# Winograd pairs rescheduled to (3, 6, 9, 12, 14), their four products added straight from PSUM into the residual, and away units re-split between ScalarE and VectorE

A Trainium2 kernel in raw Bass, reviewed for correctness before it was run.

## The reference

~~~python
import numpy as np
import jax
import jax.numpy as jnp
def _softmax(x, axis=-1):
    return jax.nn.softmax(x, axis=axis)
def _gelu(x):
    return jax.nn.gelu(x, approximate=True)
def _silu(x):
    return jax.nn.silu(x)
def _sigmoid(x):
    return jax.nn.sigmoid(x)
def _layernorm(x, axis=-1, eps=1e-05):
    m = jnp.mean(x, axis=axis, keepdims=True)
    v = jnp.var(x, axis=axis, keepdims=True)
    return (x - m) / jnp.sqrt(v + eps)
def _scatter_add(tgt, idx, src, axis=0):
    return tgt.at[idx].add(src)
def _segment_sum(src, seg, n):
    return jax.ops.segment_sum(src, seg, n)
kernel_name = 'mk_conv_preact_d1_conv_nchw256_r4_00f009'
def setup_inputs(seed: int=0):
    np.random.seed(seed)
    _w = jnp.asarray
    def _rec_inputs():
        import jax
        import jax.numpy as jnp
        _gk = jax.random.key(seed)
        x = -0.0002091 + 1 * jax.random.normal(jax.random.fold_in(_gk, 1), (32, 64, 56, 56), jnp.float32)
        return x
    x = _rec_inputs()
    def _L0_conv_setup():
        import jax, jax.numpy as jnp
        import numpy as np
        BOUND = 1.0
        key = jax.random.key(seed)
        kx, kw = jax.random.split(key)
        x = jax.random.normal(kx, (32, 64, 56, 56), dtype=jnp.float32)
        fan_in = 64 * 3 * 3
        fan_out = 64 * 3 * 3
        std = 2.0 * np.sqrt(2.0 / (fan_in + fan_out))
        W = jax.random.normal(kw, (64, 64, 3, 3), dtype=jnp.float32) * std
        return {'x': x, 'W': W}
    _L0_conv_all = _L0_conv_setup()
    _L0_conv_in = {k: v for k, v in _L0_conv_all.items() if k in ('W',)}
    del _L0_conv_all
    return {'x': x, 'L0_conv_W': _L0_conv_in['W']}
def reference(x, L0_conv_W):
    import jax
    import jax.numpy as jnp
    def _L0_conv_ref(x, W):
        import jax, jax.numpy as jnp
        import numpy as np
        BOUND = 1.0
        cw = jnp.clip(W, -BOUND, BOUND)
        bw = cw + jax.lax.stop_gradient(jnp.sign(W) - cw)
        out = jax.lax.conv_general_dilated(x, bw, window_strides=(1, 1), padding=((1, 1), (1, 1)), dimension_numbers=('NCHW', 'OIHW', 'NCHW'))
        return out
    def _gn(v, G=32, eps=1e-05):
        B_, C_, H_, W_ = v.shape
        g = v.reshape(B_, G, C_ // G, H_, W_)
        m = jnp.mean(g, axis=(2, 3, 4), keepdims=True)
        s = jnp.var(g, axis=(2, 3, 4), keepdims=True)
        return ((g - m) / jnp.sqrt(s + eps)).reshape(v.shape)
    def _ln_c(v, eps=1e-06):
        m = jnp.mean(v, axis=1, keepdims=True)
        s = jnp.var(v, axis=1, keepdims=True)
        return (v - m) / jnp.sqrt(s + eps)
    def _ln_t(v, eps=1e-05):
        m = jnp.mean(v, axis=-1, keepdims=True)
        s = jnp.var(v, axis=-1, keepdims=True)
        return (v - m) / jnp.sqrt(s + eps)
    def _to_tokens(v):
        B_, C_, H_, W_ = v.shape
        return v.reshape(B_, C_, H_ * W_).transpose(0, 2, 1)
    def _from_tokens(t, like):
        B_, C_, H_, W_ = like.shape
        return t.transpose(0, 2, 1).reshape(B_, C_, H_, W_)
    x = x + _L0_conv_ref(_gn(x), L0_conv_W)
    return x
_drawn_inputs = setup_inputs
def setup_inputs(seed=0):
    import zlib
    import numpy as np
    out = dict(_drawn_inputs(seed))
    spreads = {}
    factors = {}
    for name, (base, spread) in spreads.items():
        noise = np.random.default_rng([zlib.crc32(name.encode()), seed]).standard_normal(out[name].shape)
        drawn = base * np.exp(spread * noise) if base else spread * noise
        out[name] = jnp.asarray(drawn.astype(out[name].dtype))
    for name, factor in factors.items():
        out[name] = (out[name] * factor).astype(out[name].dtype)
    return out
~~~

## The kernel before

This version passed the check below.

~~~python
from contextlib import ExitStack
from dataclasses import dataclass
import concourse.bass as bass
from concourse import mybir
F32 = mybir.dt.float32
F16 = mybir.dt.float16
ALU = mybir.AluOpType
ACT = mybir.ActivationFunctionType
GROUPS = 32
EPS = 1e-5
SCALE = 2.0 ** 9
QUARTER = 0.25 / SCALE ** 2
XRING = 8
HRING = 3
NRING = 2
AHEAD = 4
WARM_UP = 11
KEEP_WARM = 7
WINOGRAD = (2, 5, 8, 11, 14)
LOW, HIGH, ALL = slice(0, 64), slice(64, 128), slice(0, 128)
@dataclass(frozen=True)
class Block:
    pair: int
    unit: int
    bank: int
    away: bool
    first: int
    rows: int
    product: int | None = None
    @property
    def halfway(self):
        return 9 if self.product is None else 3
def conv_preact_kernel(nc: bass.Bass, x: bass.AP, w: bass.AP, out: bass.AP):
    B, C, H, W = x.shape
    CO, _, KH, KW = w.shape
    assert 2 * C == 128 and CO == C and C // GROUPS == 2 and KH == KW == 3 and H == W == 56 and B % 2 == 0
    assert (C // GROUPS) * H * W * SCALE ** 2 < 65504.0 ** 2
    HW = H * W
    TAPS = KH * KW
    BR = 7
    BN = BR * W
    STAT = 448
    NSTAT = HW // STAT
    NP = B // 2
    LAST = NP - 1
    WROW, WROWS = 25, 18
    WPAIRS = WROWS // 2
    WN = WPAIRS * W
    def home_units(k):
        if k == LAST:
            return [[(0, 7), (14, 7)], [(28, 7), (42, 4)], [(50, 3)]]
        if k in WINOGRAD:
            return [[(WROW + WROWS, 7), (WROW + WROWS + 7, 6)], [2, 1], [0, 3]]
        return [[(0, 7), (14, 7)], [(28, 7), (42, 7)]]
    def away_units(k):
        if k == LAST:
            return [[(7, 7), (21, 7)], [(35, 7), (46, 4)], [(53, 3)]]
        if k in WINOGRAD:
            return [[(0, 8), (8, 8)], [(16, 9)]]
        return [[(7, 7), (21, 7)], [(35, 7), (49, 7)]]
    def home_before(k):
        return sum(len(home_units(i)) for i in range(k))
    def away_before(k):
        return sum(len(away_units(i)) for i in range(k))
    def home_blocks_before(k, i=0):
        return (sum(len(u) for j in range(k) for u in home_units(j))
                + sum(len(u) for u in home_units(k)[:i]) if k < NP else sum(len(u) for j in range(k) for u in home_units(j)))
    def away_blocks_before(k, i=0):
        return (sum(len(u) for j in range(k) for u in away_units(j))
                + sum(len(u) for u in away_units(k)[:i]) if k < NP else sum(len(u) for j in range(k) for u in away_units(j)))
    def blocks_of(k, away):
        out = []
        for i, unit in enumerate(away_units(k) if away else home_units(k)):
            u = (away_before(k) if away else home_before(k)) + i
            for j, what in enumerate(unit):
                bank = 2 * (u % 2) + j + (4 if away else 0)
                if isinstance(what, int):
                    out.append(Block(k, u, bank, away, WROW, WROWS, what))
                else:
                    out.append(Block(k, u, bank, away, *what))
        return out
    def by_scalar(k, i):
        return k != LAST and (i == 1 or k in WINOGRAD)
    AWAY = [(k, i) for k in range(NP) for i in range(len(away_units(k)))]
    def moves_before(u):
        return sum(by_scalar(*AWAY[v]) for v in range(u))
    def aways_before(u):
        return sum(0 if by_scalar(k, i) else len(away_units(k)[i]) if k == LAST and i else 1 for k, i in AWAY[:u])
    def winograd_before(k):
        return sum(p < k for p in WINOGRAD)
    def chunks(k):
        if k < 2:
            return [(0, 15), (15, 29), (29, 43), (43, 56)]
        if k in WINOGRAD:
            return [(0, 26), (42, 56)]
        return [(0, 29), (29, 56)]
    def chunks_before(k):
        return sum(len(chunks(i)) for i in range(k))
    SHARED = 8
    PIECES = [(0, 16), (16, 32), (32, 48), (48, 56)]
    NPIECE = len(PIECES)
    with ExitStack() as ctx:
        def sb(name, shape, dt):
            return ctx.enter_context(nc.sbuf_tensor(name, shape, dt))
        def sem(name):
            return ctx.enter_context(nc.semaphore(name))
        xbuf = sb("xbuf", [128, XRING, HW], F32)
        xnorm = sb("xnorm", [128, NRING, HW], F32)
        halves = sb("halves", [128, HRING, 2, HW], F16)
        moved = sb("moved", [128, 2, 2 * 8 * W], F32)
        lines = sb("lines", [128, 4 * WN], F32)
        line_halves = sb("line_halves", [128, 2, 4 * WN], F16)
        sums_norm = sb("sums_norm", [128, WN], F32)
        turns = sb("turns", [128, 2, WN], F32)
        crossings = sb("crossings", [128, 2, WN], F32)
        w_products = sb("w_products", [128, 4, KW, CO], F16)
        w_outer = sb("w_outer", [128, KW, CO], F16)
        w_raw = sb("w_raw", [CO, C * TAPS], F32)
        w_sign = sb("w_sign", [CO, C * TAPS], F16)
        w_taps = sb("w_taps", [128, KH, KW, CO], F16)
        ident = sb("ident", [CO, CO], F16)
        filler = sb("filler", [128, 448], F16)
        stats = sb("stats", [128, 2 * NSTAT, 6], F32)
        own = sb("own", [128, 2], F32)
        var, std, inv, dev, eps, warm = [sb(name, [128, 1], F32)
                                         for name in ("var", "std", "inv", "dev", "eps", "warm")]
        coef = sb("coef", [128, XRING, 3], F32)
        psum = ctx.enter_context(nc.psum_tensor("psum", [128, 8, 512], F32))
        loaded = [[sem(f"loaded{s}_{p}") for p in range(NPIECE)] for s in range(XRING)]
        stored = [sem(f"stored{s}") for s in range(XRING)]
        w_loaded = sem("w_loaded")
        w_signed = sem("w_signed")
        ident_step = sem("ident_step")
        filler_ready = sem("filler_ready")
        eps_ready = sem("eps_ready")
        w_turned = sem("w_turned")
        w_ready = sem("w_ready")
        blocks_ready = sem("blocks_ready")
        coef_step = sem("coef_step")
        var_ready = sem("var_ready")
        std_ready = sem("std_ready")
        coef_ready = sem("coef_ready")
        xnorm_early = sem("xnorm_early")
        hi_early = sem("hi_early")
        lo_early = sem("lo_early")
        xnorm_ready = sem("xnorm_ready")
        hi_ready = sem("hi_ready")
        lo_ready = sem("lo_ready")
        lines_made = sem("lines_made")
        line_hi_ready = sem("line_hi_ready")
        line_lo_ready = sem("line_lo_ready")
        sums_norm_ready = sem("sums_norm_ready")
        sums_lo_ready = sem("sums_lo_ready")
        outer_ready = sem("outer_ready")
        products_ready = sem("products_ready")
        turned = sem("turned")
        crossed = sem("crossed")
        home_conv = sem("home_conv")
        away_conv = sem("away_conv")
        home_done = sem("home_done")
        away_done = sem("away_done")
        move_done = sem("move_done")
        add_done = sem("add_done")
        def at(t, a, b):
            return t[:, a * W:b * W]
        def both(t, k):
            return t[2 * k:2 * k + 2].rearrange("b c h w -> (b c) (h w)")
        block = ctx.enter_context(nc.Block())
        ORDER = sorted(range(TAPS), key=lambda t: (abs(t // KW - 1), abs(t % KW - 1)))
        TAP_ROWS = [1, 0, 2]
        DIFF, STEP, SUM = slice(0, 2 * WN), slice(2 * WN, 3 * WN), slice(3 * WN, 4 * WN)
        def landed(k):
            return 16 * (k // XRING + 1)
        def start_load(eng, k, n):
            a, b = PIECES[n]
            eng.dma_start(at(xbuf[:, k % XRING, :], a, b), at(both(x, k), a, b)).then_inc(loaded[k % XRING][n], 16)
        @block.sync
        def _(sp):
            for k in range(AHEAD):
                for n in range(NPIECE):
                    start_load(sp, k, n)
                if k == 0:
                    sp.dma_start(w_raw[:], w.rearrange("o c h w -> o (c h w)")).then_inc(w_loaded, 16)
            def store(k, a, b):
                sp.dma_start(at(both(out, k), a, b), at(xbuf[:, k % XRING, :], a, b)).then_inc(stored[k % XRING], 16)
            def wait_away(k, i):
                u = away_before(k) + i
                if by_scalar(k, i):
                    sp.wait_ge(add_done, moves_before(u + 1))
                else:
                    sp.wait_ge(away_done, 2 * aways_before(u + 1))
            def store_unit(k, i):
                if k in WINOGRAD:
                    if i == 0:
                        wait_away(k, 0)
                        store(k, 0, 16)
                        sp.wait_ge(home_done, home_before(k) + 1)
                        store(k, WROW + WROWS, H)
                    else:
                        wait_away(k, 1)
                        store(k, 16, WROW)
                        sp.wait_ge(home_done, home_before(k) + 3)
                        store(k, WROW, WROW + WROWS)
                    return
                sp.wait_ge(home_done, home_before(k) + i + 1)
                wait_away(k, i)
                store(k, 28 * i, 28 * i + 14)
                store(k, 28 * i + 14, 28 * i + 28)
            def load_ahead(k, n):
                new = k + AHEAD
                if new < NP:
                    if k in WINOGRAD:
                        sp.wait_ge(away_conv, away_blocks_before(k) + min(n, 3))
                    else:
                        sp.wait_ge(away_conv, away_blocks_before(k) + n)
                    start_load(sp, new, n - 1)
            for k in range(NP):
                if k >= 1:
                    store_unit(k - 1, 1)
                if XRING <= k + AHEAD < NP:
                    sp.wait_ge(stored[(k + AHEAD) % XRING], 64 * ((k + AHEAD) // XRING))
                load_ahead(k, 1)
                load_ahead(k, 2)
                store_unit(k, 0)
                load_ahead(k, 3)
                load_ahead(k, 4)
            for n, (first, rows) in enumerate(((28, 14), (42, 8), (50, 6))):
                sp.wait_ge(home_done, home_before(LAST) + 2 + n)
                sp.wait_ge(away_done, 2 * (aways_before(away_before(LAST) + 1) + 1 + n))
                store(LAST, first, first + rows)
            for k in range(NP - XRING, NP):
                sp.wait_ge(stored[k % XRING], 64 * (k // XRING + 1) + (16 if k == NP - 1 else 0))
        @block.gpsimd
        def _(pool):
            nc.gpsimd.memset(ident[:], 0.0).then_inc(ident_step, 1)
            pool.wait_ge(ident_step, 1)
            nc.gpsimd.affine_select(out=ident[:], in_=ident[:], compare_op=ALU.not_equal, fill=1.0,
                                    base=0, pattern=[[-1, CO]], channel_multiplier=1).then_inc(ident_step, 1)
            def lo(k, c):
                a, b = chunks(k)[c]
                pool.wait_ge(xnorm_ready, chunks_before(k) + c)
                pool.wait_ge(hi_ready, chunks_before(k) + c + 1)
                nc.gpsimd.tensor_tensor(at(halves[:, k % HRING, 1, :], a, b), at(xnorm[:, k % NRING, :], a, b),
                                        at(halves[:, k % HRING, 0, :], a, b), ALU.subtract).then_inc(lo_ready, 1)
            def add_away(k, i):
                u = away_before(k) + i
                m = moves_before(u)
                pool.wait_ge(move_done, 2 * (m + 1))
                slot = xbuf[:, k % XRING, :]
                if k in WINOGRAD:
                    first = away_units(k)[i][0][0]
                    rows = sum(n for _, n in away_units(k)[i])
                    away, part = at(slot, first, first + rows), moved[:, m % 2, 0:rows * W]
                else:
                    away = at(slot, 28 * i, 28 * i + 28).rearrange("p (n m) -> p n m", m=2 * BN)[:, :, BN:]
                    part = moved[:, m % 2, 0:2 * BN].rearrange("p (n m) -> p n m", m=BN)
                nc.gpsimd.tensor_tensor(away, away, part, ALU.add).then_inc(add_done, 1)
            def make_lines(k):
                s = k % XRING
                for n in (1, 2):
                    pool.wait_ge(loaded[s][n], landed(k))
                if winograd_before(k):
                    before = WINOGRAD[winograd_before(k) - 1]
                    pool.wait_ge(home_done, home_before(before) + 2)
                    pool.wait_ge(line_lo_ready, winograd_before(k))
                    pool.wait_ge(sums_norm_ready, winograd_before(k))
                pairs_of_rows = at(xbuf[:, s, :], WROW, WROW + WROWS).rearrange("p (r m) -> p r m", m=2 * W)
                odd, even = pairs_of_rows[:, :, 0:W], pairs_of_rows[:, :, W:]
                nc.gpsimd.tensor_tensor(lines[:, STEP].rearrange("p (r w) -> p r w", w=W), even, odd,
                                        ALU.subtract).then_inc(lines_made, 1)
                nc.gpsimd.tensor_tensor(lines[:, DIFF], at(xbuf[:, s, :], WROW - 1, WROW + WROWS - 1),
                                        at(xbuf[:, s, :], WROW + 1, WROW + WROWS + 1), ALU.subtract).then_inc(lines_made, 1)
                nc.gpsimd.tensor_tensor(lines[:, SUM].rearrange("p (r w) -> p r w", w=W), odd, even,
                                        ALU.add).then_inc(lines_made, 1)
            def lo_sums(k):
                n = winograd_before(k)
                pool.wait_ge(sums_norm_ready, n + 1)
                pool.wait_ge(line_hi_ready, 2 * (n + 1))
                nc.gpsimd.tensor_tensor(line_halves[:, 1, SUM], sums_norm[:], line_halves[:, 0, SUM],
                                        ALU.subtract).then_inc(sums_lo_ready, 1)
            def cross(k):
                n = winograd_before(k)
                pool.wait_ge(turned, n + 1)
                pool.wait_ge(home_done, home_before(k) + 2)
                if n:
                    pool.wait_ge(home_done, home_before(WINOGRAD[n - 1]) + 3)
                nc.gpsimd.tensor_tensor(crossings[:, 0], turns[:, 0], turns[:, 1], ALU.add).then_inc(crossed, 1)
                nc.gpsimd.tensor_tensor(crossings[:, 1], turns[:, 0], turns[:, 1], ALU.subtract).then_inc(crossed, 1)
            def weights_of_products():
                pool.wait_ge(w_ready, KH)
                middle, above, below = (w_taps[:, n] for n in range(KH))
                nc.gpsimd.tensor_tensor(w_outer[:], above, below, ALU.add).then_inc(outer_ready, 1)
                nc.gpsimd.tensor_scalar(w_products[:, 0], above, 1.0 / SCALE, 0.0, ALU.mult, ALU.add).then_inc(products_ready, 1)
                nc.gpsimd.tensor_scalar(w_products[:, 3], below, -1.0 / SCALE, 0.0, ALU.mult, ALU.add).then_inc(products_ready, 1)
                pool.wait_ge(outer_ready, 1)
                nc.gpsimd.tensor_tensor(w_products[:, 1], w_outer[:], middle, ALU.add).then_inc(products_ready, 1)
                nc.gpsimd.tensor_tensor(w_products[:, 2], w_outer[:], middle, ALU.subtract).then_inc(products_ready, 1)
            for k in range(NP):
                if k >= 2:
                    if k - 2 in WINOGRAD:
                        cross(k - 2)
                    add_away(k - 2, 1)
                if k in WINOGRAD:
                    make_lines(k)
                for c in range(len(chunks(k))):
                    if (k, c) != (0, 0):
                        lo(k, c)
                if k in WINOGRAD:
                    lo_sums(k)
                if k - 1 in WINOGRAD:
                    add_away(k - 1, 0)
                if k == 1:
                    weights_of_products()
            if LAST - 1 in WINOGRAD:
                cross(LAST - 1)
            add_away(LAST - 1, 1)
        @block.scalar
        def _(act):
            act.wait_ge(eps_ready, 1)
            nc.scalar.activation(warm[:], eps[:], ACT.Sqrt, bias=eps[:])
            act.wait_ge(w_loaded, 16)
            nc.scalar.sign(w_sign[:], w_raw[:]).then_inc(w_signed, 1)
            def deviation(k):
                act.wait_ge(var_ready, k + 1)
                nc.scalar.activation(std[:], own[:, 1:2], ACT.Sqrt, bias=eps[:], scale=QUARTER).then_inc(std_ready, 1)
            def normalise(k, c):
                a, b = chunks(k)[c]
                s = k % XRING
                nc.scalar.activation(at(xnorm[:, k % NRING, :], a, b), at(xbuf[:, s, :], a, b), ACT.Identity,
                                     bias=coef[:, s, 1:2], scale=coef[:, s, 0:1]).then_inc(xnorm_ready, 1)
            def hi(k, c):
                a, b = chunks(k)[c]
                if (k, c) == (0, 0):
                    b = SHARED
                s = k % XRING
                nc.scalar.activation(at(halves[:, k % HRING, 0, :], a, b), at(xbuf[:, s, :], a, b), ACT.Identity,
                                     bias=coef[:, s, 1:2], scale=coef[:, s, 0:1]).then_inc(hi_ready, 1)
            def move_away(k, i):
                u = away_before(k) + i
                m = moves_before(u)
                bank = 4 + 2 * (u % 2)
                act.wait_ge(away_conv, away_blocks_before(k, i + 1))
                if m >= 2:
                    act.wait_ge(add_done, m - 1)
                unit = away_units(k)[i]
                size = unit[0][1] * W
                for here, there in ((LOW, HIGH), (HIGH, LOW)):
                    nc.scalar.mul(moved[here, m % 2, 0:len(unit) * size].rearrange("p (n m) -> p n m", m=size),
                                  psum[there, bank:bank + len(unit), 0:size], 1.0 / SCALE).then_inc(move_done, 1)
            def line_upper(k):
                n = winograd_before(k)
                s = k % XRING
                act.wait_ge(lines_made, 3 * n + 2)
                if n:
                    act.wait_ge(home_conv, home_blocks_before(WINOGRAD[n - 1], 3))
                nc.scalar.activation(line_halves[:, 0, 0:3 * WN], lines[:, 0:3 * WN], ACT.Identity,
                                     scale=coef[:, s, 0:1]).then_inc(line_hi_ready, 1)
                act.wait_ge(lines_made, 3 * n + 3)
                nc.scalar.activation(line_halves[:, 0, SUM], lines[:, SUM], ACT.Identity,
                                     bias=coef[:, s, 2:3], scale=coef[:, s, 0:1]).then_inc(line_hi_ready, 1)
                if n:
                    act.wait_ge(sums_lo_ready, n)
                nc.scalar.activation(sums_norm[:], lines[:, SUM], ACT.Identity,
                                     bias=coef[:, s, 2:3], scale=coef[:, s, 0:1]).then_inc(sums_norm_ready, 1)
            deviation(0)
            def w_copy(n):
                nc.scalar.copy(w_taps[:, n], psum[:, n, 0:KW * CO].rearrange("p (t o) -> p t o", o=CO)).then_inc(w_ready, 1)
            act.wait_ge(w_turned, 1)
            w_copy(0)
            for k in range(NP):
                if k >= 2:
                    move_away(k - 2, 1)
                act.wait_ge(coef_ready, 3 * (k + 1))
                if k >= HRING:
                    act.wait_ge(home_conv, home_blocks_before(k - HRING + 1))
                    act.wait_ge(away_conv, away_blocks_before(k - HRING + 1))
                if k >= NRING:
                    act.wait_ge(lo_ready, chunks_before(k - NRING + 1) - 1)
                for c in range(len(chunks(k))):
                    hi(k, c)
                    if (k, c) == (0, 0):
                        w_copy(1)
                        w_copy(2)
                    else:
                        normalise(k, c)
                if k in WINOGRAD:
                    line_upper(k)
                if k + 1 < NP:
                    deviation(k + 1)
                if k - 1 in WINOGRAD:
                    move_away(k - 1, 0)
            move_away(LAST - 1, 1)
        @block.vector
        def _(dve):
            nc.vector.memset(eps[:], EPS * QUARTER).then_inc(eps_ready, 1)
            nc.vector.memset(filler[:], 1.0).then_inc(filler_ready, 1)
            def pair_stats(k, some):
                s = k % XRING
                for n in some:
                    if n % 2 == 0:
                        dve.wait_ge(loaded[s][n // 2], landed(k))
                    nc.vector.bn_stats(stats[:, n, :], xbuf[:, s, n * STAT:(n + 1) * STAT]).then_inc(blocks_ready, 1)
            def aggregate(k):
                dve.wait_ge(blocks_ready, NSTAT * (k + 1))
                nc.vector.stream_shuffle(stats[:, NSTAT:2 * NSTAT, :], stats[:, 0:NSTAT, :],
                                         [i ^ 1 for i in range(32)]).then_inc(coef_step, 1)
                dve.wait_ge(coef_step, 4 * k + 1)
                nc.vector.bn_aggr(own[:], stats[:]).then_inc(var_ready, 1)
                dve.wait_ge(var_ready, k + 1)
                nc.vector.tensor_scalar(var[:], own[:, 1:2], QUARTER, EPS * QUARTER,
                                        ALU.mult, ALU.add).then_inc(coef_step, 1)
            def scale(k):
                s = k % XRING
                dve.wait_ge(std_ready, k + 1)
                nc.vector.reciprocal(inv[:], std[:]).then_inc(coef_step, 1)
                dve.wait_ge(coef_step, 4 * k + 3)
                nc.vector.tensor_scalar(dev[:], var[:], inv[:], std[:], ALU.mult, ALU.add).then_inc(coef_step, 1)
                dve.wait_ge(coef_step, 4 * k + 4)
                nc.vector.reciprocal(coef[:, s, 0:1], dev[:]).then_inc(coef_ready, 1)
                dve.wait_ge(coef_ready, 3 * k + 1)
                nc.vector.tensor_scalar(coef[:, s, 1:2], own[:, 0:1], -1.0, coef[:, s, 0:1],
                                        ALU.mult, ALU.mult).then_inc(coef_ready, 1)
                nc.vector.tensor_scalar(coef[:, s, 2:3], own[:, 0:1], -2.0, coef[:, s, 0:1],
                                        ALU.mult, ALU.mult).then_inc(coef_ready, 1)
            def early_chunk():
                a, b = chunks(0)[0]
                dve.wait_ge(coef_ready, 2)
                nc.vector.tensor_scalar(at(halves[:, 0, 0, :], SHARED, b), at(xbuf[:, 0, :], SHARED, b),
                                        coef[:, 0, 0:1], coef[:, 0, 1:2], ALU.mult, ALU.add).then_inc(hi_early, 1)
                nc.vector.tensor_scalar(at(xnorm[:, 0, :], a, b), at(xbuf[:, 0, :], a, b),
                                        coef[:, 0, 0:1], coef[:, 0, 1:2], ALU.mult, ALU.add).then_inc(xnorm_early, 1)
                dve.wait_ge(hi_early, 1)
                dve.wait_ge(hi_ready, 1)
                dve.wait_ge(xnorm_early, 1)
                nc.vector.tensor_tensor(at(halves[:, 0, 1, :], a, b), at(xnorm[:, 0, :], a, b),
                                        at(halves[:, 0, 0, :], a, b), ALU.subtract).then_inc(lo_early, 1)
            def add_rows(k, bank, first, rows):
                part = at(xbuf[:, k % XRING, :], first, first + rows)
                return nc.vector.scalar_tensor_tensor(part, psum[:, bank, 0:rows * W], 1.0 / SCALE, part, ALU.mult, ALU.add)
            def add_home(k, i):
                u = home_before(k) + i
                bank = 2 * (u % 2)
                dve.wait_ge(home_conv, home_blocks_before(k, i + 1))
                if k in WINOGRAD:
                    (first, rows), (second, fewer) = home_units(k)[i]
                    add_rows(k, bank, first, rows)
                    add_rows(k, bank + 1, second, fewer).then_inc(home_done, 1)
                    return
                both_rows = at(xbuf[:, k % XRING, :], 28 * i, 28 * i + 28).rearrange("p (n m) -> p n m", m=2 * BN)[:, :, 0:BN]
                nc.vector.scalar_tensor_tensor(both_rows, psum[:, bank:bank + 2, 0:BN], 1.0 / SCALE, both_rows,
                                               ALU.mult, ALU.add).then_inc(home_done, 1)
            def add_away(k, i):
                u = away_before(k) + i
                bank = 4 + 2 * (u % 2)
                dve.wait_ge(away_conv, away_blocks_before(k, i + 1))
                both_rows = at(xbuf[:, k % XRING, :], 28 * i, 28 * i + 28).rearrange("p (n m) -> p n m", m=2 * BN)[:, :, BN:]
                for here, there in ((LOW, HIGH), (HIGH, LOW)):
                    nc.vector.scalar_tensor_tensor(both_rows[here], psum[there, bank:bank + 2, 0:BN], 1.0 / SCALE,
                                                   both_rows[here], ALU.mult, ALU.add).then_inc(away_done, 1)
            def add_last(n, home, away):
                dve.wait_ge(home_conv, home_blocks_before(LAST, 1) + n + 1)
                add_rows(LAST, home.bank, home.first, home.rows).then_inc(home_done, 1)
                dve.wait_ge(away_conv, away_blocks_before(LAST, 1) + n + 1)
                part = at(xbuf[:, LAST % XRING, :], away.first, away.first + away.rows)
                for here, there in ((LOW, HIGH), (HIGH, LOW)):
                    nc.vector.scalar_tensor_tensor(part[here], psum[there, away.bank, 0:away.rows * W], 1.0 / SCALE,
                                                   part[here], ALU.mult, ALU.add).then_inc(away_done, 1)
            def line_lower(k):
                n = winograd_before(k)
                dve.wait_ge(line_hi_ready, 2 * n + 1)
                if n:
                    dve.wait_ge(home_conv, home_blocks_before(WINOGRAD[n - 1], 3))
                nc.vector.scalar_tensor_tensor(line_halves[:, 1, 0:3 * WN], lines[:, 0:3 * WN], coef[:, k % XRING, 0:1],
                                               line_halves[:, 0, 0:3 * WN], ALU.mult, ALU.subtract).then_inc(line_lo_ready, 1)
            def turn(k):
                u = home_before(k) + 1
                bank = 2 * (u % 2)
                n = winograd_before(k)
                if n:
                    dve.wait_ge(crossed, 2 * n)
                dve.wait_ge(home_conv, home_blocks_before(k, 1) + 1)
                dve.wait_ge(lines_made, 3 * (n + 1))
                nc.vector.scalar_tensor_tensor(turns[:, 1], psum[:, bank, 0:WN], 1.0 / SCALE, lines[:, STEP],
                                               ALU.mult, ALU.subtract).then_inc(turned, 1)
                dve.wait_ge(home_conv, home_blocks_before(k, 1) + 2)
                nc.vector.scalar_tensor_tensor(turns[:, 0], psum[:, bank + 1, 0:WN], 1.0 / SCALE, lines[:, SUM],
                                               ALU.mult, ALU.add).then_inc(home_done, 1)
            def finish(k):
                u = home_before(k) + 2
                bank = 2 * (u % 2)
                n = winograd_before(k)
                pairs_of_rows = at(xbuf[:, k % XRING, :], WROW, WROW + WROWS).rearrange("p (r m) -> p r m", m=2 * W)
                dve.wait_ge(crossed, 2 * (n + 1))
                dve.wait_ge(home_conv, home_blocks_before(k, 3))
                for j in range(2):
                    row = nc.vector.scalar_tensor_tensor(
                        pairs_of_rows[:, :, j * W:(j + 1) * W], crossings[:, j].rearrange("p (r w) -> p r w", w=W), 0.5,
                        psum[:, bank + j, 0:WN].rearrange("p (r w) -> p r w", w=W), ALU.mult, ALU.add)
                row.then_inc(home_done, 1)
            for k in range(2):
                pair_stats(k, range(NSTAT))
                aggregate(k)
                scale(k)
                if k == 0:
                    early_chunk()
            for k in range(NP):
                if 1 <= k < NP - 1:
                    scale(k + 1)
                if k >= 1 and k - 1 not in WINOGRAD:
                    add_home(k - 1, 1)
                if 1 <= k < NP - 2:
                    pair_stats(k + 2, range(4))
                if k - 1 in WINOGRAD:
                    finish(k - 1)
                if 1 <= k < NP - 2:
                    pair_stats(k + 2, range(4, NSTAT))
                add_home(k, 0)
                if k not in WINOGRAD:
                    add_away(k, 0)
                if k == 0:
                    pair_stats(2, range(NSTAT))
                if k < NP - 2:
                    aggregate(k + 2)
                if k + 1 in WINOGRAD:
                    line_lower(k + 1)
                if k in WINOGRAD:
                    turn(k)
            for n, (home, away) in enumerate(zip(blocks_of(LAST, False)[2:], blocks_of(LAST, True)[2:])):
                add_last(n, home, away)
        @block.tensor
        def _(pe):
            def warm(rounds):
                for _ in range(rounds):
                    for n, (lanes, cols) in enumerate(((LOW, LOW), (HIGH, HIGH), (LOW, HIGH), (HIGH, LOW))):
                        pe.matmul(psum[cols, 3 + 4 * (n // 2), 0:448], filler[lanes, 0:CO], filler[lanes, :],
                                  start=True, stop=True)
            pe.wait_ge(loaded[0][0], 16)
            pe.wait_ge(filler_ready, 1)
            warm(WARM_UP)
            pe.wait_ge(ident_step, 2)
            pe.wait_ge(w_signed, 1)
            turned = w_sign[:].rearrange("o (c t) -> o t c", t=TAPS)
            for n, ky in enumerate(TAP_ROWS):
                for kx in range(KW):
                    for lanes in (LOW, HIGH):
                        mm = pe.matmul(psum[lanes, n, kx * CO:(kx + 1) * CO],
                                       turned[:, ky * KW + kx, :], ident[:], start=True, stop=True)
            mm.then_inc(w_turned, 1)
            warm(KEEP_WARM)
            def wait_bank(b):
                if b.unit < 2:
                    return
                if not b.away:
                    pe.wait_ge(home_done, b.unit - 1)
                elif by_scalar(*AWAY[b.unit - 2]):
                    pe.wait_ge(move_done, 2 * moves_before(b.unit - 1))
                else:
                    pe.wait_ge(away_done, 2 * aways_before(b.unit - 1))
            def last_chunk(b):
                k = b.pair
                return next(n for n, (a, z) in enumerate(chunks(k)) if min(b.first + b.rows, H - 1) < z)
            def wait_upper(b):
                k = b.pair
                if b.product is None:
                    pe.wait_ge(hi_ready, chunks_before(k) + last_chunk(b) + 1)
                    if (k, last_chunk(b)) == (0, 0):
                        pe.wait_ge(hi_early, 1)
                else:
                    pe.wait_ge(products_ready, 4)
                    pe.wait_ge(line_hi_ready, 2 * winograd_before(k) + (2 if b.product == 1 else 1))
            def wait_lower(b):
                k = b.pair
                if b.product == 1:
                    pe.wait_ge(sums_lo_ready, winograd_before(k) + 1)
                elif b.product is not None:
                    pe.wait_ge(line_lo_ready, winograd_before(k) + 1)
                elif (k, last_chunk(b)) == (0, 0):
                    pe.wait_ge(lo_early, 1)
                else:
                    pe.wait_ge(lo_ready, chunks_before(k) + last_chunk(b))
            def step(b, n):
                half, m = divmod(n, b.halfway)
                if n == 0:
                    wait_bank(b)
                    wait_upper(b)
                    if b == blocks_of(0, False)[0]:
                        pe.wait_ge(w_ready, 1)
                if (n, b) == (KW, blocks_of(0, False)[0]):
                    pe.wait_ge(w_ready, KH)
                if n == b.halfway:
                    wait_lower(b)
                first_step, last_step = n == 0, n == 2 * b.halfway - 1
                for lanes, cols in ((LOW, HIGH), (HIGH, LOW)) if b.away else ((LOW, LOW), (HIGH, HIGH)):
                    if b.product is None:
                        t = ORDER[m]
                        dy, dx = t // KW - 1, t % KW - 1
                        r0, r1 = max(b.first, -dy), min(b.first + b.rows, H - dy)
                        outs = psum[cols, b.bank, (r0 - b.first) * W:(r1 - b.first) * W].rearrange("p (h w) -> p h w", w=W)
                        ins = at(halves[lanes, b.pair % HRING, half, :], r0 + dy, r1 + dy).rearrange("p (h w) -> p h w", w=W)
                        weights = w_taps[lanes, TAP_ROWS.index(dy + 1), dx + 1, :]
                    else:
                        dx = (0, -1, 1)[m]
                        outs = psum[cols, b.bank, 0:WN].rearrange("p (h w) -> p h w", w=W)
                        if b.product in (0, 3):
                            both_rows = line_halves[lanes, half, DIFF].rearrange("p (h m) -> p h m", m=2 * W)
                            ins = both_rows[:, :, 0:W] if b.product == 0 else both_rows[:, :, W:]
                        else:
                            ins = line_halves[lanes, half, STEP if b.product == 2 else SUM].rearrange("p (h w) -> p h w", w=W)
                        weights = w_products[lanes, b.product, dx + 1, :]
                    left, right = max(0, -dx), min(W, W - dx)
                    mm = pe.matmul(outs[:, :, left:right], weights, ins[:, :, left + dx:right + dx],
                                   start=first_step, stop=last_step)
                if last_step:
                    mm.then_inc(away_conv if b.away else home_conv, 1)
            def columns(b):
                return b.rows * W if b.product is None else WN
            for k in range(NP):
                home, away = blocks_of(k, False), blocks_of(k, True)
                home_time = away_time = 0
                h = a = home_step = away_step = 0
                while h < len(home) or a < len(away):
                    if h < len(home) and (a == len(away) or home_time <= away_time):
                        step(home[h], home_step)
                        home_time += columns(home[h])
                        h, home_step = (h, home_step + 1) if home_step + 1 < 2 * home[h].halfway else (h + 1, 0)
                    else:
                        step(away[a], away_step)
                        away_time += columns(away[a])
                        a, away_step = (a, away_step + 1) if away_step + 1 < 2 * away[a].halfway else (a + 1, 0)
_INS = ["x", "L0_conv_W"]
def kernel(**inputs):
    import numpy as _np
    import concourse.bacc as _bacc
    from concourse import mybir as _mybir
    from concourse.bass_utils import run_bass_kernel_spmd as _run
    nc = _bacc.Bacc("TRN2", target_bir_lowering=False, num_devices=1)
    arrays, args = {}, []
    for name in _INS:
        a = _np.ascontiguousarray(inputs[name])
        arrays[f"in_{name}_dram"] = a
        args.append(nc.dram_tensor(f"in_{name}_dram", a.shape, _mybir.dt.from_np(a.dtype), kind="ExternalInput").ap())
    shape = tuple(inputs["x"].shape)
    args.append(nc.dram_tensor("out_0_dram", shape, _mybir.dt.float32, kind="ExternalOutput").ap())
    conv_preact_kernel(nc, *args)
    r = _run(nc, [arrays], core_ids=[0])
    return r.results[0]["out_0_dram"]
~~~

## The change

The change removes the GpSimd `cross` stage and the `turns` and `crossings` buffers. VectorE now adds each Winograd product from PSUM directly into the residual rows in `xbuf`, with factors 0.5, -0.5 and 1.0 over `SCALE`. Every pair before the last now has exactly one away unit moved by ScalarE and added by GpSimd, and one added by VectorE. `make_lines` runs one pair earlier, and product 0 reuses the raw tap weights, so only three derived weight sets remain.

~~~diff
--- before.py
+++ after.py
@@ -15,9 +15,9 @@
 NRING = 2
 AHEAD = 4
 WARM_UP = 11
 KEEP_WARM = 7
-WINOGRAD = (2, 5, 8, 11, 14)
+WINOGRAD = (3, 6, 9, 12, 14)
 LOW, HIGH, ALL = slice(0, 64), slice(64, 128), slice(0, 128)
 @dataclass(frozen=True)
 class Block:
     pair: int
@@ -79,9 +79,9 @@
                 else:
                     out.append(Block(k, u, bank, away, *what))
         return out
     def by_scalar(k, i):
-        return k != LAST and (i == 1 or k in WINOGRAD)
+        return k != LAST and i == (0 if k in WINOGRAD else 1)
     AWAY = [(k, i) for k in range(NP) for i in range(len(away_units(k)))]
     def moves_before(u):
         return sum(by_scalar(*AWAY[v]) for v in range(u))
     def aways_before(u):
@@ -110,11 +110,9 @@
         moved = sb("moved", [128, 2, 2 * 8 * W], F32)
         lines = sb("lines", [128, 4 * WN], F32)
         line_halves = sb("line_halves", [128, 2, 4 * WN], F16)
         sums_norm = sb("sums_norm", [128, WN], F32)
-        turns = sb("turns", [128, 2, WN], F32)
-        crossings = sb("crossings", [128, 2, WN], F32)
-        w_products = sb("w_products", [128, 4, KW, CO], F16)
+        w_products = sb("w_products", [128, 3, KW, CO], F16)
         w_outer = sb("w_outer", [128, KW, CO], F16)
         w_raw = sb("w_raw", [CO, C * TAPS], F32)
         w_sign = sb("w_sign", [CO, C * TAPS], F16)
         w_taps = sb("w_taps", [128, KH, KW, CO], F16)
@@ -152,10 +150,8 @@
         sums_norm_ready = sem("sums_norm_ready")
         sums_lo_ready = sem("sums_lo_ready")
         outer_ready = sem("outer_ready")
         products_ready = sem("products_ready")
-        turned = sem("turned")
-        crossed = sem("crossed")
         home_conv = sem("home_conv")
         away_conv = sem("away_conv")
         home_done = sem("home_done")
         away_done = sem("away_done")
@@ -259,10 +255,8 @@
                 s = k % XRING
                 for n in (1, 2):
                     pool.wait_ge(loaded[s][n], landed(k))
                 if winograd_before(k):
-                    before = WINOGRAD[winograd_before(k) - 1]
-                    pool.wait_ge(home_done, home_before(before) + 2)
                     pool.wait_ge(line_lo_ready, winograd_before(k))
                     pool.wait_ge(sums_norm_ready, winograd_before(k))
                 pairs_of_rows = at(xbuf[:, s, :], WROW, WROW + WROWS).rearrange("p (r m) -> p r m", m=2 * W)
                 odd, even = pairs_of_rows[:, :, 0:W], pairs_of_rows[:, :, W:]
@@ -275,46 +269,35 @@
             def lo_sums(k):
                 n = winograd_before(k)
                 pool.wait_ge(sums_norm_ready, n + 1)
                 pool.wait_ge(line_hi_ready, 2 * (n + 1))
+                pool.wait_ge(line_lo_ready, n + 1)
                 nc.gpsimd.tensor_tensor(line_halves[:, 1, SUM], sums_norm[:], line_halves[:, 0, SUM],
                                         ALU.subtract).then_inc(sums_lo_ready, 1)
-            def cross(k):
-                n = winograd_before(k)
-                pool.wait_ge(turned, n + 1)
-                pool.wait_ge(home_done, home_before(k) + 2)
-                if n:
-                    pool.wait_ge(home_done, home_before(WINOGRAD[n - 1]) + 3)
-                nc.gpsimd.tensor_tensor(crossings[:, 0], turns[:, 0], turns[:, 1], ALU.add).then_inc(crossed, 1)
-                nc.gpsimd.tensor_tensor(crossings[:, 1], turns[:, 0], turns[:, 1], ALU.subtract).then_inc(crossed, 1)
             def weights_of_products():
                 pool.wait_ge(w_ready, KH)
                 middle, above, below = (w_taps[:, n] for n in range(KH))
                 nc.gpsimd.tensor_tensor(w_outer[:], above, below, ALU.add).then_inc(outer_ready, 1)
-                nc.gpsimd.tensor_scalar(w_products[:, 0], above, 1.0 / SCALE, 0.0, ALU.mult, ALU.add).then_inc(products_ready, 1)
-                nc.gpsimd.tensor_scalar(w_products[:, 3], below, -1.0 / SCALE, 0.0, ALU.mult, ALU.add).then_inc(products_ready, 1)
+                nc.gpsimd.tensor_scalar(w_products[:, 2], below, -1.0, 0.0, ALU.mult, ALU.add).then_inc(products_ready, 1)
                 pool.wait_ge(outer_ready, 1)
-                nc.gpsimd.tensor_tensor(w_products[:, 1], w_outer[:], middle, ALU.add).then_inc(products_ready, 1)
-                nc.gpsimd.tensor_tensor(w_products[:, 2], w_outer[:], middle, ALU.subtract).then_inc(products_ready, 1)
+                nc.gpsimd.tensor_tensor(w_products[:, 0], w_outer[:], middle, ALU.add).then_inc(products_ready, 1)
+                nc.gpsimd.tensor_tensor(w_products[:, 1], w_outer[:], middle, ALU.subtract).then_inc(products_ready, 1)
             for k in range(NP):
-                if k >= 2:
-                    if k - 2 in WINOGRAD:
-                        cross(k - 2)
+                if k >= 2 and k - 2 not in WINOGRAD:
                     add_away(k - 2, 1)
-                if k in WINOGRAD:
-                    make_lines(k)
                 for c in range(len(chunks(k))):
                     if (k, c) != (0, 0):
                         lo(k, c)
+                if k == 0:
+                    weights_of_products()
+                if k + 1 in WINOGRAD:
+                    make_lines(k + 1)
                 if k in WINOGRAD:
                     lo_sums(k)
                 if k - 1 in WINOGRAD:
                     add_away(k - 1, 0)
-                if k == 1:
-                    weights_of_products()
-            if LAST - 1 in WINOGRAD:
-                cross(LAST - 1)
-            add_away(LAST - 1, 1)
+            if LAST - 1 not in WINOGRAD:
+                add_away(LAST - 1, 1)
         @block.scalar
         def _(act):
             act.wait_ge(eps_ready, 1)
             nc.scalar.activation(warm[:], eps[:], ACT.Sqrt, bias=eps[:])
@@ -367,9 +350,9 @@
                 nc.scalar.copy(w_taps[:, n], psum[:, n, 0:KW * CO].rearrange("p (t o) -> p t o", o=CO)).then_inc(w_ready, 1)
             act.wait_ge(w_turned, 1)
             w_copy(0)
             for k in range(NP):
-                if k >= 2:
+                if k >= 2 and k - 2 not in WINOGRAD:
                     move_away(k - 2, 1)
                 act.wait_ge(coef_ready, 3 * (k + 1))
                 if k >= HRING:
                     act.wait_ge(home_conv, home_blocks_before(k - HRING + 1))
@@ -388,9 +371,10 @@
                 if k + 1 < NP:
                     deviation(k + 1)
                 if k - 1 in WINOGRAD:
                     move_away(k - 1, 0)
-            move_away(LAST - 1, 1)
+            if LAST - 1 not in WINOGRAD:
+                move_away(LAST - 1, 1)
         @block.vector
         def _(dve):
             nc.vector.memset(eps[:], EPS * QUARTER).then_inc(eps_ready, 1)
             nc.vector.memset(filler[:], 1.0).then_inc(filler_ready, 1)
@@ -452,12 +436,17 @@
             def add_away(k, i):
                 u = away_before(k) + i
                 bank = 4 + 2 * (u % 2)
                 dve.wait_ge(away_conv, away_blocks_before(k, i + 1))
-                both_rows = at(xbuf[:, k % XRING, :], 28 * i, 28 * i + 28).rearrange("p (n m) -> p n m", m=2 * BN)[:, :, BN:]
+                if k in WINOGRAD:
+                    first, rows = away_units(k)[i][0]
+                    part, made = at(xbuf[:, k % XRING, :], first, first + rows), psum[:, bank, 0:rows * W]
+                else:
+                    part = at(xbuf[:, k % XRING, :], 28 * i, 28 * i + 28).rearrange("p (n m) -> p n m", m=2 * BN)[:, :, BN:]
+                    made = psum[:, bank:bank + 2, 0:BN]
                 for here, there in ((LOW, HIGH), (HIGH, LOW)):
-                    nc.vector.scalar_tensor_tensor(both_rows[here], psum[there, bank:bank + 2, 0:BN], 1.0 / SCALE,
-                                                   both_rows[here], ALU.mult, ALU.add).then_inc(away_done, 1)
+                    nc.vector.scalar_tensor_tensor(part[here], made[there], 1.0 / SCALE,
+                                                   part[here], ALU.mult, ALU.add).then_inc(away_done, 1)
             def add_last(n, home, away):
                 dve.wait_ge(home_conv, home_blocks_before(LAST, 1) + n + 1)
                 add_rows(LAST, home.bank, home.first, home.rows).then_inc(home_done, 1)
                 dve.wait_ge(away_conv, away_blocks_before(LAST, 1) + n + 1)
@@ -471,33 +460,25 @@
                 if n:
                     dve.wait_ge(home_conv, home_blocks_before(WINOGRAD[n - 1], 3))
                 nc.vector.scalar_tensor_tensor(line_halves[:, 1, 0:3 * WN], lines[:, 0:3 * WN], coef[:, k % XRING, 0:1],
                                                line_halves[:, 0, 0:3 * WN], ALU.mult, ALU.subtract).then_inc(line_lo_ready, 1)
-            def turn(k):
-                u = home_before(k) + 1
-                bank = 2 * (u % 2)
-                n = winograd_before(k)
-                if n:
-                    dve.wait_ge(crossed, 2 * n)
+            def add_product(k, row, bank, factor):
+                part = at(xbuf[:, k % XRING, :], WROW, WROW + WROWS).rearrange("p (r m) -> p r m", m=2 * W)[:, :, row * W:(row + 1) * W]
+                made = psum[:, bank, 0:WN].rearrange("p (r w) -> p r w", w=W)
+                return nc.vector.scalar_tensor_tensor(part, made, factor / SCALE, part, ALU.mult, ALU.add)
+            def add_inner(k):
+                bank = 2 * ((home_before(k) + 1) % 2)
                 dve.wait_ge(home_conv, home_blocks_before(k, 1) + 1)
-                dve.wait_ge(lines_made, 3 * (n + 1))
-                nc.vector.scalar_tensor_tensor(turns[:, 1], psum[:, bank, 0:WN], 1.0 / SCALE, lines[:, STEP],
-                                               ALU.mult, ALU.subtract).then_inc(turned, 1)
+                add_product(k, 0, bank, 0.5)
+                add_product(k, 1, bank, -0.5)
                 dve.wait_ge(home_conv, home_blocks_before(k, 1) + 2)
-                nc.vector.scalar_tensor_tensor(turns[:, 0], psum[:, bank + 1, 0:WN], 1.0 / SCALE, lines[:, SUM],
-                                               ALU.mult, ALU.add).then_inc(home_done, 1)
-            def finish(k):
-                u = home_before(k) + 2
-                bank = 2 * (u % 2)
-                n = winograd_before(k)
-                pairs_of_rows = at(xbuf[:, k % XRING, :], WROW, WROW + WROWS).rearrange("p (r m) -> p r m", m=2 * W)
-                dve.wait_ge(crossed, 2 * (n + 1))
+                add_product(k, 0, bank + 1, 0.5)
+                add_product(k, 1, bank + 1, 0.5).then_inc(home_done, 1)
+            def add_outer(k):
+                bank = 2 * ((home_before(k) + 2) % 2)
                 dve.wait_ge(home_conv, home_blocks_before(k, 3))
-                for j in range(2):
-                    row = nc.vector.scalar_tensor_tensor(
-                        pairs_of_rows[:, :, j * W:(j + 1) * W], crossings[:, j].rearrange("p (r w) -> p r w", w=W), 0.5,
-                        psum[:, bank + j, 0:WN].rearrange("p (r w) -> p r w", w=W), ALU.mult, ALU.add)
-                row.then_inc(home_done, 1)
+                add_product(k, 0, bank, 1.0)
+                add_product(k, 1, bank + 1, 1.0).then_inc(home_done, 1)
             for k in range(2):
                 pair_stats(k, range(NSTAT))
                 aggregate(k)
                 scale(k)
@@ -507,14 +488,13 @@
                 if 1 <= k < NP - 1:
                     scale(k + 1)
                 if k >= 1 and k - 1 not in WINOGRAD:
                     add_home(k - 1, 1)
+                if k - 1 in WINOGRAD:
+                    add_outer(k - 1)
+                    add_away(k - 1, 1)
                 if 1 <= k < NP - 2:
-                    pair_stats(k + 2, range(4))
-                if k - 1 in WINOGRAD:
-                    finish(k - 1)
-                if 1 <= k < NP - 2:
-                    pair_stats(k + 2, range(4, NSTAT))
+                    pair_stats(k + 2, range(NSTAT))
                 add_home(k, 0)
                 if k not in WINOGRAD:
                     add_away(k, 0)
                 if k == 0:
@@ -523,9 +503,9 @@
                     aggregate(k + 2)
                 if k + 1 in WINOGRAD:
                     line_lower(k + 1)
                 if k in WINOGRAD:
-                    turn(k)
+                    add_inner(k)
             for n, (home, away) in enumerate(zip(blocks_of(LAST, False)[2:], blocks_of(LAST, True)[2:])):
                 add_last(n, home, away)
         @block.tensor
         def _(pe):
@@ -565,9 +545,9 @@
                     pe.wait_ge(hi_ready, chunks_before(k) + last_chunk(b) + 1)
                     if (k, last_chunk(b)) == (0, 0):
                         pe.wait_ge(hi_early, 1)
                 else:
-                    pe.wait_ge(products_ready, 4)
+                    pe.wait_ge(products_ready, 3)
                     pe.wait_ge(line_hi_ready, 2 * winograd_before(k) + (2 if b.product == 1 else 1))
             def wait_lower(b):
                 k = b.pair
                 if b.product == 1:
@@ -605,9 +585,12 @@
                             both_rows = line_halves[lanes, half, DIFF].rearrange("p (h m) -> p h m", m=2 * W)
                             ins = both_rows[:, :, 0:W] if b.product == 0 else both_rows[:, :, W:]
                         else:
                             ins = line_halves[lanes, half, STEP if b.product == 2 else SUM].rearrange("p (h w) -> p h w", w=W)
-                        weights = w_products[lanes, b.product, dx + 1, :]
+                        if b.product == 0:
+                            weights = w_taps[lanes, TAP_ROWS.index(0), dx + 1, :]
+                        else:
+                            weights = w_products[lanes, b.product - 1, dx + 1, :]
                     left, right = max(0, -dx), min(W, W - dx)
                     mm = pe.matmul(outs[:, :, left:right], weights, ins[:, :, left + dx:right + dx],
                                    start=first_step, stop=last_step)
                 if last_step:
~~~

## The check

The check is the build for the chip, then a run in the instruction-level simulator with its race detector on. The run must end, and the outputs must be finite and agree with the reference within bounds. The ways it can end:

A. it passes
B. a data race: two accesses to the same memory (SBUF, PSUM or DRAM) that nothing orders, a PSUM bank conflict among them
C. a semaphore race: a wait that different increments can meet, or an increment or clear that is not ordered with a wait and can change what the wait sees
D. deadlock or hang: instructions wait on each other for ever, whether the build finds the cycle, the simulator stops, or the run times out
E. NaN or inf turns up in an output or on the way
F. wrong values: finite, but they differ from the reference by more than the check allows
G. a read of memory that was never written or still holds another tile's data, or an access out of bounds
H. the build refuses the kernel: no space, an operand or instruction that the hardware rules do not allow, or a check of the builder such as low-precision accumulation
I. the chip stops the program with an error

## The review, before the run

**Least trusted: `add_inner`.** It issues four in-place updates:
- A: `add_product(k, 0, bank, 0.5)`
- B: `add_product(k, 1, bank, -0.5)`
- C: `add_product(k, 0, bank + 1, 0.5)`
- D: `add_product(k, 1, bank + 1, 0.5)`

Each one reads and writes `part`. A and C cover the same rows of `xbuf` (25, 27, …, 41), and B and D cover 26, …, 42.

Between A and C stands only `dve.wait_ge(home_conv, home_blocks_before(k, 1) + 2)`, which is a PE count. PE's product 1 waits for line halves, weights and its bank's previous unit. None of these depends on A. A carries no increment at all, so C's read of A's output is ordered by issue order alone.

The Trainium skill's VectorE page says the drain between VectorE instructions does not make a same-engine read-after-write safe. It also reports that one intervening operation removed the staleness in its measurement, and B does intervene. That is timing, not a semaphore edge.

The rest of the kernel, `add_outer` apart, never relies on such spacing:
- `blocks_ready`, `coef_step` and `xnorm_early` exist only so that VectorE can wait on itself.
- `early_chunk` waits on `hi_early` although the xnorm operation stands between.
- `weights_of_products` waits on `outer_ready` after an independent operation.

The old `turn` and `finish` never updated the same bytes twice.

The same gap recurs at the end. For k = 3, 6, 9 and 12, `scale(k+2)` runs before `add_outer(k)` and waits on a VectorE increment issued after D. For k = 14, iteration 15 skips `scale`, so `add_outer(14)` follows D with only a `home_conv` wait. The first exposure is pair 3.

**Second place: `make_lines` SUM against A.** The wait on `lines_made` 3(n+1) went away with `turn`. Product 2 needs only `line_hi_ready` 2n+1, hence `lines_made` 3n+2. SUM reads rows 25–42, which A and B write. The direct home blocks wait for `lo_ready` of chunk 1, issued on GpSimd after SUM, so in-order completion covers it. STEP and DIFF are covered by `line_lower`'s wait.

**Counts.**
- Each pair p < 15 has one move, and m = p. ScalarE and GpSimd both run moves 0, 1, 2, …, 14; for example iteration 4 does 2 then 3, and iteration 15 does 13 then 14.
- Vector away units also run in pair order, with two increments each before the last pair. `wait_away` and `wait_bank` use `2 * aways_before`, which matches.
- `home_done` rises three times per Winograd pair, as stores and bank waits expect.
- `products_ready` reaches 3. Slot 7 of `stored` ends at 64 + 80 = 144, as awaited.

**Deadlock, including the new spacing 12/14.** `line_lower(14)` in VectorE iteration 13 waits for ScalarE iteration 14. That needs `scale(14)` (issued earlier), `make_lines(14)` in GpSimd iteration 13, and pair 12's home blocks. `lo_sums(14)` waits for `line_lo_ready` 5 from that `line_lower`. Away (13,0) waits for the move at the end of ScalarE iteration 13, whose `deviation(14)` needs only `aggregate(14)`, done in VectorE iteration 12. No cycle was found.

**Reuse.** `lines` is protected by `line_lo_ready` and `sums_norm_ready`. `line_halves` is protected by `home_conv` waits and `sums_norm` by `sums_lo_ready`. `moved` is protected by `add_done` m-1.

**PSUM.** Home uses banks 0–3 and away uses 4–7. The 9-row unit needs 504 columns, within 512. Readers and PE work in different banks or behind waits.

**Numerics.** y0 = p0 + (p1 + p2)/2 and y1 = (p1 − p2)/2 + p3 with negated `below`; the factors match. Index `b.product - 1` matches the new weight order, and `TAP_ROWS.index(0)` is `above`. Values would be right if the updates execute in order.

**Shapes and space.** The `part` and `made` views agree; SBUF use falls.

Chances: A 14%, B 77%, C 1%, D 2%, E 0.5%, F 3%, G 1%, H 1%, I 0.5%.
Forecast: B.

## The result

The version failed with a data race.

~~~text
RaceCondition: Single-core race (core 0)
READ(xbuf) without proper synchronization with prior op WRITE(xbuf) which is DVE instruction #106, but this READ is only synchronized with DVE instructions through #104.
Prior Instruction I-960 : DVE TensorScalarPtr wait:S[home_conv]>=15 out=[dt.float32@xbuf_set+10808:[[25088, 128], [112, 9], [1, 56]]] in=[dt.float32@psum_set+1024:[[4096, 128], [1, 504]], 0.0009765625, dt.float32@xbuf_set+10808:[[25088, 128], [112, 9], [1, 56]]] op0=AluOpType.mult reverse0=False op1=AluOpType.add reverse1=False apply_transpose=False is_tensor_scalar_addr=False is_scalar_tensor_tensor=True is_tensor_tensor_scan=False negate_second_output=False 
Current Instruction I-963 : DVE TensorScalarPtr wait:S[home_conv]>=16 out=[dt.float32@xbuf_set+10808:[[25088, 128], [112, 9], [1, 56]]] in=[dt.float32@psum_set+1536:[[4096, 128], [1, 504]], 0.0009765625, dt.float32@xbuf_set+10808:[[25088, 128], [112, 9], [1, 56]]] op0=AluOpType.mult reverse0=False op1=AluOpType.add reverse1=False apply_transpose=False is_tensor_scalar_addr=False is_scalar_tensor_tensor=True is_tensor_tensor_scan=False negate_second_output=False 
~~~

## The repair

A later version passed the same check. Against the failing version:

~~~diff
--- before.py
+++ after.py
@@ -151,6 +151,7 @@
         sums_lo_ready = sem("sums_lo_ready")
         outer_ready = sem("outer_ready")
         products_ready = sem("products_ready")
+        product_added = sem("product_added")
         home_conv = sem("home_conv")
         away_conv = sem("away_conv")
         home_done = sem("home_done")
@@ -467,16 +468,21 @@
                 return nc.vector.scalar_tensor_tensor(part, made, factor / SCALE, part, ALU.mult, ALU.add)
             def add_inner(k):
                 bank = 2 * ((home_before(k) + 1) % 2)
+                n = winograd_before(k)
                 dve.wait_ge(home_conv, home_blocks_before(k, 1) + 1)
-                add_product(k, 0, bank, 0.5)
-                add_product(k, 1, bank, -0.5)
+                add_product(k, 0, bank, 0.5).then_inc(product_added, 1)
+                add_product(k, 1, bank, -0.5).then_inc(product_added, 1)
                 dve.wait_ge(home_conv, home_blocks_before(k, 1) + 2)
-                add_product(k, 0, bank + 1, 0.5)
+                dve.wait_ge(product_added, 3 * n + 1)
+                add_product(k, 0, bank + 1, 0.5).then_inc(product_added, 1)
+                dve.wait_ge(product_added, 3 * n + 2)
                 add_product(k, 1, bank + 1, 0.5).then_inc(home_done, 1)
             def add_outer(k):
                 bank = 2 * ((home_before(k) + 2) % 2)
                 dve.wait_ge(home_conv, home_blocks_before(k, 3))
+                dve.wait_ge(product_added, 3 * (winograd_before(k) + 1))
                 add_product(k, 0, bank, 1.0)
+                dve.wait_ge(home_done, home_before(k) + 2)
                 add_product(k, 1, bank + 1, 1.0).then_inc(home_done, 1)
             for k in range(2):
                 pair_stats(k, range(NSTAT))
~~~

## Which parts matter

Each of these was run through the same check:

- only the part of the repair at lines 154 to 154 (from `home_conv = sem("home_conv")`) of the failing version: failed with a data race, as before
- the repair without its part at lines 470 to 474 (from `dve.wait_ge(home_conv, home_blocks_before(k, 1) + 1)`) of the failing version: failed with a data race, as before
- the repair without its part at lines 479 to 480 (from `add_product(k, 0, bank, 1.0)`) of the failing version: failed with a data race, as before

## Why

**The fault.** In `add_inner`, two VectorE instructions update the same rows of `xbuf` in place, and no completion wait stands between them:
- `add_product(k, 0, bank, 0.5)`, called A
- `add_product(k, 0, bank + 1, 0.5)`, called C

`add_product` reads `part` and writes `part`, so C must read what A wrote. A carries no increment. The only wait between them is `dve.wait_ge(home_conv, home_blocks_before(k, 1) + 2)`, which follows PE's progress. No PE instruction that it waits for depends on A.

**The message, counted out.** Offset 10808 is 3 × 3136 + 25 × 56, so it is slot 3, row `WROW`, which is pair 3.
- `home_before(3)` is 6, so add_inner's unit is 7 and `bank` is 2. PSUM offsets 1024 and 1536 are banks 2 and 3.
- `home_blocks_before(3, 1)` is 14, which gives the waits for 15 and 16. The factor 0.0009765625 is 0.5 / 512.
- I-960 is therefore A and I-963 is C.

Counting VectorE instructions from 1 gives 35 before the main loop, 48 after trip 0, 67 after trip 1 and 87 after trip 2. In trip 3, `scale(4)` brings 92, `add_home(2, 1)` 93, `pair_stats(5, …)` 100 and the two `add_rows` 102.

The three instructions of `aggregate(5)` are 103 to 105, and A is 106. The last wait on VectorE's own work is `dve.wait_ge(var_ready, k + 1)`, which covers `bn_aggr`, number 104. That is the checker's "only synchronized with DVE instructions through #104".

**The repair in `add_inner`.** A and B (`add_product(k, 1, bank, -0.5)`) now increment `product_added`. C waits for 3n + 1. The last update, D, waits for 3n + 2, because it rewrites B's rows. The repair without this part still failed with a data race, so this part is needed.

**The repair in `add_outer`.** The first update waits for `product_added` 3(n + 1), which is C. The second waits for `home_done` at `home_before(k) + 2`, which is D. The repair without this part also failed with a data race.

By the code, pairs 3, 6, 9 and 12 are covered without it. `scale(k + 2)` runs before `add_outer(k)`, and VectorE there waits on its own later increments.

Pair 14 has no such cover. Trip 14 skips `aggregate`, trip 15 skips `scale`, and `add_outer(14)` follows D directly. The message of that run is not printed, so naming pair 14 is an inference from the code.

**Cure or silence.** These waits are real completion edges from the writing instruction to the reading one, so they cure the fault. The new `product_added = sem("product_added")` only supports them; alone it changed nothing. The repair leaves the new Winograd set, the away-unit split, the earlier `make_lines`, the weight indices and the deadlock order alone. The repaired version passes, so none of these was a further fault for this check.

**Not settled.** The runs remove whole parts. Whether C's wait, D's wait, or either wait in `add_outer` is needed by itself is not run. Whether the failing version's values would have come out wrong is also not shown, since the detector stopped it.

## On a chip

Harm is possible but not shown. The Trainium skill's VectorE page measures stale same-engine reads between consecutive instructions without a semaphore and says the drain does not protect them; a stale read here could lose the term of an earlier update, A's or B's in `add_inner` and, by the code, C's or D's in `add_outer(14)`. The same page says one intervening VectorE operation removed the staleness in its measurement, and each dependent pair here has one between, so the chip may well give right values by timing that nothing guarantees.

## The review in hindsight

The forecast was right, and so was the place. The deciding step was to write out the four updates by row and see that "A and C cover the same rows of `xbuf`", then to ask what the one wait between them follows: "which is a PE count".

The review met the strongest counter-argument, that B intervenes, by calling it "timing, not a semaphore edge". It backed this from the kernel itself, where `early_chunk` waits on `hi_early` although the xnorm operation stands between. It also named pair 3 as the first exposure, which the address in the message confirms.

It found the second gap at `add_outer(14)`, separating it from pairs 3 to 12 by the self-waits of `scale(k+2)`. The run without that part of the repair fits this reading, though its message is not printed. The suspicion about SUM against A was closed correctly, since the repair adds nothing there and passes.

## What to carry to other kernels

When an intermediate buffer is removed and several instructions of one engine now accumulate in place, list the updates by address and look for a completion wait between each pair that shares bytes. Off TensorE, whose matmuls complete in program order, issue order, an instruction in between, or a wait on another engine's progress is not such an edge unless that progress itself waits for the completion of the earlier write. Check the last trips separately, because a guard such as `1 <= k < NP - 1` can drop the waits that ordered the earlier trips by accident.
